# A change to a kernel

A Trainium2 kernel in raw Bass. Each change is traced through the code before it is run; then its result is given, and at the end why.

## The inputs

The reference program's inputs, by name, type and shape:

~~~text
x: float32 [16, 128, 128]
ctx_1024: float32 [16, 128, 128]
L0_attn_gamma1: float32 [128]
L0_attn_beta1: float32 [128]
L0_attn_wq: float32 [128, 16, 8]
L0_attn_wk: float32 [128, 16, 8]
L0_attn_wv: float32 [128, 16, 8]
L0_attn_wo: float32 [16, 8, 128]
L0_attn_w1: float32 [128, 512]
L0_attn_b1: float32 [512]
L0_attn_w2: float32 [512, 128]
L0_attn_b2: float32 [128]
L0_xattn_q_w: float32 [128, 128]
L0_xattn_q_b: float32 [128]
L0_xattn_kv_w: float32 [256, 128]
L0_xattn_kv_b: float32 [256]
L0_xattn_qn_w: float32 [8]
L0_xattn_qn_b: float32 [8]
L0_xattn_kn_w: float32 [8]
L0_xattn_kn_b: float32 [8]
L0_xattn_out_w: float32 [128, 128]
L0_xattn_out_b: float32 [128]
L0_ffn_W1: float32 [8, 128, 512]
L0_ffn_b1: float32 [8, 512]
L0_ffn_W2: float32 [8, 512, 128]
L0_ffn_b2: float32 [8, 128]
~~~

## The kernel

This version passes the check below. Parts that the changes do not touch are left out, as marked.

~~~python
from contextlib import ExitStack
import numpy as np
import concourse.bass as bass
from concourse import mybir
F32 = mybir.dt.float32
BF16 = mybir.dt.bfloat16
I32 = mybir.dt.int32
U32 = mybir.dt.uint32
ALU = mybir.AluOpType
ACT = mybir.ActivationFunctionType
AX = mybir.AxisListType
P = 128
B = 16
H = 16
HD = 8
GB = 4
G = B // GB
W = GB * P
NTOK = B * P
NF = 4
NE = 8
SLOTS = B + NE - 1
BLOCK = 3
REGION = NTOK + BLOCK * P
BLOCKS = NTOK // (BLOCK * P) + NE
ROW = P + 4
STAB = 0.001
LN_EXP = "natural_log_exp_and_others"
NO_TOKEN = 65536.0
TERMS_K = (0, 0, 0, 1, 1, 2)
TERMS_Q = (0, 1, 2, 0, 1, 0)
KROWS = HD * len(TERMS_K)
# ... lines 33 to 38 stand in the diff
SMALL = 224
def block_sem(n):
    return n * XS_SEMS // BLOCKS
def constants():
    i = np.arange(P)
    same = (i[:, None] // HD == i[None, :] // HD).astype(np.float32)
    d = i % 64 // 8
    feature = 16 * (i % 8) + 8 * (i // 64) + d
    permute = (i[:, None] == feature[None, :]).astype(np.float32)
    freq = 1.0 / 10000.0 ** (np.arange(0, HD, 2, dtype=np.float32) / HD)
    ang = np.arange(P, dtype=np.float32)[None, :] * freq[d // 2][:, None]
    scale = HD ** -0.5
# ... lines 51 to 55 left out
    mats = {
        "ident": np.eye(P), "center": (np.eye(P) - same / HD) @ permute,
        "mean8": permute.T @ (same / HD) @ permute, "same_head": same, "rotate": permute.T @ rot @ permute, "cos": np.cos(ang) * scale, "sin": np.sin(ang) * scale,
# ... lines 59 to 61 left out
    small[:, 0:H] = i[:, None] // HD == np.arange(H)[None, :]
# ... lines 63 to 68 left out
def decoder_layer(nc, x, ctx_in, attn_w, w1, w2, col_params, row_params, xw, eW1, eb1, eW2, eb2, consts, ones_row,
                  out):
    packed_scr = [nc.dram_tensor(f"{n}_packed_scratch", (2, HD, len(TERMS_K), HD, NTOK), BF16).ap() for n in "kq"]
    sorted_scr = nc.dram_tensor("sorted_scratch", (NE * REGION, ROW), F32).ap()
    out_rows = out.rearrange("b s e -> (b s) e")
    with ExitStack() as ctx:
        def sb(name, shape, dt=F32):
            return ctx.enter_context(nc.sbuf_tensor(name, shape, dt))
        def sem(name):
            return ctx.enter_context(nc.semaphore(name))
        X = sb("X", [P, NTOK])
        N = sb("N", [P, NTOK])
        LNT = sb("LNT", [P, NTOK])
        QP = sb("QP", [P, NTOK])
        KP = sb("KP", [P, NTOK])
        V = sb("V", [P, NTOK])
        ADD = sb("ADD", [P, NTOK])
        CTX = sb("CTX", [P, NTOK])
        KVS = sb("KVS", [P, B, P + H])
        PART = sb("PART", [P, 2, 3, W], BF16)
        QPK = sb("QPK", [P, H // 2, NTOK], BF16)
        KPK = sb("KPK", [P, H // 2, NTOK], BF16)
        EW1 = sb("EW1", [P, NE, NF * P])
        EW2 = sb("EW2", [P, NE, NF, P])
        ew1_f = EW1[:, :, :].rearrange("p e f -> p (e f)")
        ew2_f = EW2[:, :, :, :].rearrange("p e c d -> p (e c d)")
# ... lines 95 to 109 stand in the diff
        HE = kpk_f[:, BLOCK * BLOCKS * ROW:BLOCK * BLOCKS * ROW + 2 * NF * P].rearrange("p (c t) -> p c t", c=2 * NF)
        C = sb("C", [P, len(CONSTS) * P + SMALL])
        K = {n: C[:, i * P:(i + 1) * P] for i, n in enumerate(CONSTS)}
        head_mask = C[:, len(CONSTS) * P:len(CONSTS) * P + H]
        expert_no = C[:, len(CONSTS) * P + 16:len(CONSTS) * P + 16 + NE]
        token_no = C[:, len(CONSTS) * P + 32:len(CONSTS) * P + 48]
        region = C[:, len(CONSTS) * P + 48:len(CONSTS) * P + 48 + NE]
# ... lines 117 to 120 left out
        W1 = sb("W1", [P, NF * P])
        W2 = sb("W2", [P, NF, P])
# ... lines 123 to 128 left out
        rows = sb("rows", [P, 3, P])
        EB1 = sb("EB1", [P, NE, NF])
# ... lines 131 to 133 left out
        mv = sb("mv", [P, 4, B, 2])
        lnv = sb("lnv", [P, 4, B])
        rstd = sb("rstd", [P, 4, B])
        RD = sb("RD", [P, B, H])
        M = sb("M", [P, RING, H])
        NEGM = sb("NEGM", [H, RING, P], BF16)
# ... lines 140 to 145 left out
        more = V[:, 2 * W:2 * W + NE * (B - 1)].rearrange("p (e k) -> p e k", e=NE)
        cnt = V[:, 3 * W + P:3 * W + P + 6 * NE].rearrange("p (a k e) -> p a k e", a=3, k=2)
        first = sb("first", [P, 2, NE + 1])
        later = V[:, 3 * W:3 * W + BLOCKS * (NE - 1)].rearrange("p (n e) -> p n e", n=BLOCKS)
# ... lines 150 to 162 left out
        ps = ctx.enter_context(nc.psum_tensor("ps", [P, 8, W], F32))
        def cs(g):
            return slice(g * W, (g + 1) * W)
        def blk(t, b):
            return t[:, b * P:(b + 1) * P]
# ... lines 168 to 173 left out
        def var_bank(t, g):
            return (0, 0, 4, 5)[g] if t else (7 if g < G - 1 else 1)
# ... lines 176 to 179 left out
        SQ = (KQ, QP); RS = (KS, KP); NORMED = (KN, V)
# ... lines 181 to 188 left out
        ld_exp = sem("ld_exp")
# ... lines 190 to 204 left out
        s_f2 = sem("s_f2"); s_g2 = sem("s_g2"); s_y = sem("s_y")
# ... lines 206 to 208 left out
        s_kc = sem("s_kc"); s_v2 = sem("s_v2"); s_va1 = sem("s_va1"); s_vaug = sem("s_vaug")
# ... lines 210 to 225 left out
        s_sc = sem("s_sc"); s_exp = sem("s_exp"); s_pv = sem("s_pv")
        s_otc = sem("s_otc"); s_otT = sem("s_otT")
        s_rd2 = sem("s_rd2"); s_on = sem("s_on")
        s_oT = sem("s_oT"); s_oTs = sem("s_oTs"); s_pr = sem("s_pr"); s_y2 = sem("s_y2"); s_x2 = sem("s_x2")
        s_x2id = sem("s_x2id")
# ... lines 231 to 238 left out
        s_elv = sem("s_elv"); s_ers = sem("s_ers"); s_outn = sem("s_outn")
# ... lines 240 to 249 left out
        def _(sp):
            xv = x.rearrange("b s e -> s b e")
            for g in range(G):
                sp.dma_start(rows_of(X, g), xv[:, g * GB:(g + 1) * GB, :]).then_inc(ld_x[g], 16)
                if g == 0:
                    sp.dma_start(C[:, 0:2 * P], consts[:, 0:2 * P]).then_inc(ld_mats, 16)
            sp.dma_start(cols[:, 0:12], col_params).then_inc(ld_small, 16)
            sp.dma_start(CTX[:, :].rearrange("p (b e) -> p b e", b=B), ctx_in.rearrange("b s e -> s b e")).then_inc(ld_ctx, 16)
            sp.dma_start(WA[:, :, :], attn_w.rearrange("n e f -> e n f")).then_inc(ld_attn, 16)
            sp.dma_start(XW[:, :, :], xw.rearrange("n o i -> o n i")).then_inc(ld_xw, 16)
            sp.dma_start(C[:, 2 * P:], consts[:, 2 * P:]).then_inc(ld_const, 16)
            sp.dma_start(rows[:, :, :], row_params[None, :, :].to_broadcast([P, 3, P])).then_inc(ld_rows, 16)
            sp.dma_start(W1[:, :], w1).then_inc(ld_ffn, 16)
            sp.dma_start(W2[:, :, :], w2.rearrange("(c p) e -> p c e", p=P)).then_inc(ld_ffn, 16)
            for r in (KROWS, HALF + KROWS):
                sp.dma_start(KPK[r:r + 1, :, :], ones_row).then_inc(ld_ones, 16)
            def write_parts(t, g):
                for n in range(3):
                    sp.wait_ge((s_hi, s_mid, s_lo)[n][t], g + 1)
                    for m in [m for m, part in enumerate((TERMS_K, TERMS_Q)[t]) if part == n]:
# ... lines 270 to 275 stand in the diff
            for g in range(G + 1):
                if g < G:
                    write_parts(0, g)
                if g >= 1:
                    read_packed(0, g - 1)
            sp.wait_ge(s_n8[0], G)
            sp.wait_ge(s_kc, G)
            sp.wait_ge(s_v2, G)
            sp.dma_start(EB1[:, :, :], eb1).then_inc(ld_exp, 16)
            sp.dma_start(EW1[:, :, :], eW1.rearrange("e d f -> d e f")).then_inc(ld_exp, 16)
            for g in range(G):
# ... lines 287 to 293 stand in the diff
            for h in range(NE):
                sp.dma_start(sorted_scr[bass.ds(free[h], BLOCK * P), :].rearrange("(s p) r -> p s r", p=P),
                             fill[:, None, :].to_broadcast([P, BLOCK, ROW])).then_inc(s_pad, 16)
            sp.wait_ge(s_rows, 1)
            row = registers(rowi[0:1, :], mybir.EngineType.SP, 0, NE * REGION - BLOCK * P)
            sp.wait_ge(s_sort, 16 * B)
            sp.wait_ge(s_pad, 16 * NE)
            sp.wait_ge(s_sc, 4 * B)
            for n in range(BLOCKS):
                sp.dma_start(XS[:, BLOCK * n:BLOCK * (n + 1), :],
                             sorted_scr[bass.ds(row[n], BLOCK * P), :].rearrange("(s p) r -> p s r", p=P)).then_inc(s_xs[block_sem(n)], 16)
        @block.tensor
        def _(pe):
            mm = nc.tensor.matmul
            def transposes(bank, src, g, done, k=GB):
                for j in range(k):
                    last = nc.tensor.transpose(ps[:, bank, j * P:(j + 1) * P], blk(src, g * GB + j), K["ident"])
                last.then_inc(done, 1)
            def keep_clock(n):
                for _ in range(n):
                    mm(ps[:, 7, 0:P], K["ident"], K["ident"], start=True, stop=True)
            pe.wait_ge(ld_mats, 16)
            def rows_to_features(n, g):
# ... lines 317 to 319 left out
                transposes(g % 2, N, g, s_nT[n])
            def qkv(g):
# ... lines 322 to 326 left out
                mm(ps[:, 2 + g % 2, :], WQ, LNT[:, cs(g)], start=True, stop=True).then_inc(s_q, 1)
# ... lines 328 to 330 left out
                for i in range(2):
                    for j in range(GB):
                        last = mm(ps[:, 4 + 2 * (g % 2) + i, j * P:(j + 1) * P],
                                  blk(LNT, g * GB + j), (WK, WV)[i], start=True, stop=True)
# ... lines 335 to 349 left out
            for n, right in enumerate((K["center"], K["center"], K["ident"], K["ident"])):
                mm(ps[:, 3, n * P:(n + 1) * P], XW[:, n, :], right, start=True, stop=True)
            mm(ps[:, 2, 0:1], K["center"], QB, start=True, stop=True)
            mm(ps[:, 2, 1:2], K["center"], KB, start=True, stop=True).then_inc(s_prep, 1)
            def keys(g):
# ... lines 355 to 358 left out
                mm(ps[:, head_bank(0, g), :], XWT[:, 1, :], CTXT[:, cs(g)], start=True, stop=True).then_inc(s_kc, 1)
                for j in range(GB):
                    last = mm(ps[:, var_bank(0, g), j * P:(j + 1) * P], blk(CTXT, g * GB + j), XWT[:, 2, :],
                              start=True, stop=True)
                last.then_inc(s_v2, 1)
            def variances(t, g):
# ... lines 365 to 367 left out
                mm(ps[:, var_bank(t, g), :], K["mean8"], SQ[t][:, cs(g)], start=True, stop=True).then_inc(s_var[t], 1)
            pe.wait_ge(ld_const, 16)
            for g in range(G):
# ... lines 371 to 377 left out
                for j in range(GB):
                    b = g * GB + j
                    mm(ps[:, g % 2, j * P:(j + 1) * P], blk(KP, b), blk(V, b), start=True, stop=True)
                    last = mm(ps[:, 2 + g % 2, j:j + 1], blk(KP, b), K["ones"][:, 0:1], start=True, stop=True)
# ... lines 382 to 388 left out
            for g in range(G):
# ... lines 390 to 392 left out
                for j in range(GB):
                    b = g * GB + j
                    last = mm(ps[:, 4 + j // 2, (j % 2) * 2 * P:(j % 2) * 2 * P + P + H],
                              blk(QP, b), KVS[:, b, 0:P + H], start=True, stop=True)
# ... lines 397 to 401 left out
            for g in range(G):
# ... lines 403 to 407 left out
                transposes(g % 2, KP, g, s_attT)
            for g in range(G):
# ... lines 410 to 412 left out
                for j in range(GB):
                    last = mm(ps[:, 2 + g % 2, j * P:(j + 1) * P], blk(QP, g * GB + j), WO, start=True, stop=True)
# ... lines 415 to 422 left out
            def ffn1(g):
                pe.wait_ge(s_lnT[1], g + 1)
                for c in range(NF):
                    if g >= 1:
                        pe.wait_ge(s_g1, NF * (g - 1) + c + 1)
# ... lines 428 to 430 left out
                    mm(ps[:, 4 + c, :], W1[:, c * P:(c + 1) * P], LNT[:, cs(g)], start=True, stop=True).then_inc(s_f1, 1)
                    if g == 0 and c == 0:
                        variances(0, G - 1)
            def x1_T(g):
                pe.wait_ge(s_norm[2], g + 1)
                if g >= 2:
                    pe.wait_ge(s_g1, NF * G)
                transposes(x1_bank(g), N, g, s_nT[2])
            def queries(g):
# ... lines 440 to 442 left out
                mm(ps[:, head_bank(1, g), :], XWT[:, 0, :], LNT[:, cs(g)], start=True, stop=True).then_inc(s_qc, 1)
            def rotate(g):
                pe.wait_ge(s_aff[1], g + 1)
                if g == 1:
                    pe.wait_ge(s_g1, NF * G)
# ... lines 448 to 451 left out
                mm(ps[:, rot_bank(g), :], K["rotate"], V[:, cs(g)], start=True, stop=True).then_inc(s_rot, 1)
            def ffn2(g):
                pe.wait_ge(s_g1, NF * (g + 1))
# ... lines 455 to 458 left out
                for j in range(GB):
                    o = ps[:, 2 + g % 2, j * P:(j + 1) * P]
                    for c in range(NF):
                        mm(o, HT[g % 2][:, c, j * P:(j + 1) * P], W2[:, c, :], start=(c == 0), stop=False)
                    last = mm(o, K["row0"], rows[:, 0, :], start=False, stop=True)
# ... lines 464 to 470 left out
                last.then_inc(s_f2, 1)
# ... lines 472 to 508 left out
            def score_for_max(u, j):
                b, par, half = max_unit(u)
                t = slice(b * P, (b + 1) * P)
                last = mm(ps[:, u % 2, j * P:(j + 1) * P], QPK[HALF * par:HALF * par + KROWS, 4 * half + j, t],
                          KPK[HALF * par:HALF * par + KROWS, 4 * half + j, t], start=True, stop=True)
# ... lines 514 to 521 left out
            def max_T(b):
# ... lines 523 to 525 left out
                nc.tensor.transpose(ps[0:H, 7, 0:P], M[:, b % RING, :], K["ident"]).then_inc(s_mT, 1)
            def scores(u, m):
                b, par, half = unit(u)
# ... lines 529 to 540 left out
                for j in range(4):
                    last = mm(ps[:, 2 + u % 2, j * P:(j + 1) * P], KPK[HALF * par:HALF * par + KROWS + 1, 4 * half + j, t],
                              QPK[HALF * par:HALF * par + KROWS + 1, 4 * half + j, t], start=True, stop=True)
                    if j == 3:
                        last.then_inc(s_sc, 1)
                    if m < 4 * B:
                        score_for_max(m, j)
            def times_v(u):
                b, par, half = unit(u)
                pe.wait_ge(s_exp, u + 1)
                if u % 4 == 0 and b >= 2:
                    pe.wait_ge(s_otc, b - 1)
                if u == 0:
                    pe.wait_ge(s_lv[1], G)
                if u == 4:
                    pe.wait_ge(s_t2, G)
# ... lines 557 to 565 stand in the diff
                if b == 0:
                    pe.wait_ge(s_t2, 3)
                if b >= 1:
                    pe.wait_ge(s_on, b)
                if b >= GB and b % GB == 0:
# ... lines 571 to 577 stand in the diff
                pe.wait_ge(s_on, GB * (g + 1))
                transposes(4, KP, g, s_oT)
            def ranks(g):
                pe.wait_ge(s_oh, g + 1)
                b = slice(g * GB, (g + 1) * GB)
                o = ps[:, 7, 0:GB * NE]
                mm(o, K["lower"], OH[:, b, :].rearrange("p b e -> p (b e)"), start=True, stop=False)
                last = mm(o, K["ones"], CUM[:, b, :].rearrange("p b e -> p (b e)"), start=False, stop=True)
                if g == G - 1:
                    last = mm(ps[:, 7, GB * NE:(GB + 1) * NE], K["ones"], CUM[:, B, :], start=True, stop=True)
                last.then_inc(s_rank, 1)
            def project(g):
                pe.wait_ge(s_oTs, g + 1)
                pe.wait_ge(s_on, min(GB * (g + 1) + 1, B))
                for j in range(GB):
                    last = mm(ps[:, 4, j * P:(j + 1) * P], blk(QP, g * GB + j), XWT[:, 3, :], start=True, stop=True)
                last.then_inc(s_pr, 1)
            pe.wait_ge(s_g1, NF * G)
# ... lines 596 to 656 left out
                if n == 0 or block_sem(n) != block_sem(n - 1):
                    pe.wait_ge(s_xs[block_sem(n)], 16 * sum(block_sem(m) == block_sem(n) for m in range(BLOCKS)))
                if n >= 2:
                    pe.wait_ge(s_xst, n - 1)
                for j in range(BLOCK):
                    last = nc.tensor.transpose(ps[:, n % 2, j * P:(j + 1) * P], XS[:, BLOCK * n + j, 0:P], K["ident"])
                last.then_inc(s_xsT, 1)
# ... lines 664 to 670 stand in the diff
                        e = (h + c // NF) % NE
                        last = mm(ps[:, c // 2, (c % 2) * P:(c % 2 + 1) * P], EW1[:, e, (c % NF) * P:(c % NF + 1) * P],
                                  XST[:, bass.ds((t + shift[h]) * P, P)], start=True, stop=True)
                        if c % 2 == 1:
                            last.then_inc(s_h, 1)
                    pe.wait_ge(s_res, t + 1)
                    for c in range(2 * NF):
                        e = (h + c // NF) % NE
                        if c % 2 == 0:
                            pe.wait_ge(s_ha if c < NF else s_hb, t * 2 + c % NF // 2 + 1)
                        last = mm(ps[:, 4, 0:P], HE[:, c, :], EW2[:, e, c % NF, :], start=(c == 0), stop=(c == 2 * NF - 1))
                    last.then_inc(s_ye, 1)
        @block.scalar
        def _(act):
            A = nc.scalar.activation
            def inv_std(n, g, eps):
                act.wait_ge(s_mv[n], g + 1)
                b = slice(g * GB, (g + 1) * GB)
                A(lnv[:, n, b], mv[:, n, b, 1], ACT.Ln, bias=eps).then_inc(s_lnv[n], 1)
                act.wait_ge(s_lnv[n], g + 1)
                A(rstd[:, n, b], lnv[:, n, b], ACT.Exp, scale=-0.5).then_inc(s_rstd[n], 1)
# ... lines 692 to 697 left out
            def square(t, g, done_mm, bias):
                act.wait_ge(done_mm, g + 1)
                if t == 1:
                    A(V[:, cs(g)], ps[:, head_bank(t, g), :], ACT.Identity, bias=bias)
                A(SQ[t][:, cs(g)], ps[:, head_bank(t, g), :], ACT.Square, bias=bias).then_inc(s_sq[t], 1)
            def head_inv_std(t, g):
                act.wait_ge(s_var[t], g + 1)
                A(RS[t][:, cs(g)], ps[:, var_bank(t, g), :], ACT.Ln, bias=1e-6).then_inc(s_lv[t], 1)
                act.wait_ge(s_lv[t], g + 1)
                A(RS[t][:, cs(g)], RS[t][:, cs(g)], ACT.Exp, scale=-0.5).then_inc(s_rs[t], 1)
            def high_part(t, g):
# ... lines 709 to 713 left out
                nc.scalar.copy(PART[:, g % 2, 0, :], (KN, ADD)[t][:, cs(g)]).then_inc(s_hi[t], 1)
            def middle_part(t, g):
                act.wait_ge(s_r1[t], g + 1)
                nc.scalar.copy(PART[:, g % 2, 1, :], (KQ, KP)[t][:, cs(g)]).then_inc(s_mid[t], 1)
# ... lines 718 to 720 left out
            def copy_x1T(g):
                act.wait_ge(s_nT[2], g + 1)
                nc.scalar.copy(LNT[:, cs(g)], ps[:, x1_bank(g), :]).then_inc(s_lnT[2], 1)
            act.wait_ge(ld_small, 16)
            def copy_v(g):
                act.wait_ge(s_kv, 2 * g + 2)
                nc.scalar.copy(V[:, cs(g)], ps[:, 5 + 2 * (g % 2), :]).then_inc(s_v, 1)
# ... lines 728 to 735 left out
            for g in range(G):
                act.wait_ge(s_cT, g + 1)
                nc.scalar.copy(CTXT[:, cs(g)], ps[:, g % 2, :]).then_inc(s_cTs, 1)
            act.wait_ge(s_prep, 1)
            nc.scalar.copy(XWT[:, :, :].rearrange("p n e -> p (n e)"), ps[:, 3, :]).then_inc(s_xwt, 1)
            nc.scalar.copy(cols[:, 16:18], ps[:, 2, 0:2]).then_inc(s_xwt, 1)
# ... lines 742 to 747 left out
            for g in range(G):
                act.wait_ge(s_attT, g + 1)
                nc.scalar.copy(QP[:, cs(g)], ps[:, g % 2, :]).then_inc(s_attTs, 1)
# ... lines 751 to 759 left out
            for g in range(G + 1):
# ... lines 761 to 767 left out
                if g < G:
                    for c in range(NF):
                        act.wait_ge(s_f1, NF * g + c + 1)
                        if g >= 2 and c == 0:
                            act.wait_ge(s_f2, g - 1)
                        A(HT[g % 2][:, c, :], ps[:, 4 + c, :], ACT.Gelu, bias=B1C[:, c:c + 1]).then_inc(s_g1, 1)
# ... lines 774 to 785 left out
                if g >= 1:
                    act.wait_ge(s_f2, g)
# ... lines 788 to 791 left out
            def negate_max(b):
# ... lines 793 to 795 left out
                A(NEGM[:, b % RING, :], ps[0:H, 7, 0:P], ACT.Copy, scale=-1.0).then_inc(s_negm, 1)
# ... lines 797 to 810 left out
            def copy_oT(g):
                act.wait_ge(s_oT, g + 1)
                nc.scalar.copy(QP[:, cs(g)], ps[:, 4, :]).then_inc(s_oTs, 1)
            def copy_results(b):
                act.wait_ge(s_pv, 4 * (b + 1))
                if b == 0:
# ... lines 817 to 823 stand in the diff
                A(lnv[:, 3, b], mv[:, 3, b, 1], ACT.Ln, bias=1e-5).then_inc(s_elv, 1)
                act.wait_ge(s_elv, g + 1)
                A(rstd[:, 3, b], lnv[:, 3, b], ACT.Exp, scale=-0.5).then_inc(s_ers, 1)
            for u in range(4 * B):
                b, r = divmod(u, 4)
                act.wait_ge(s_sc, u + 1)
                if u >= 4:
                    act.wait_ge(s_pv, u - 3)
                A(EXPS[:, u % 4, :], ps[:, 2 + u % 2, :], ACT.Exp).then_inc(s_exp, 1)
                if u == 0:
# ... lines 834 to 842 stand in the diff
                if r == 2 and b >= 1:
                    copy_results(b - 1)
                if r == 3 and b > GB and b % GB == 1:
                    copy_oT(b // GB - 1)
                if r == 2 and b > GB and b % GB == 3:
                    inv_std_x2(b // GB - 1)
            copy_results(B - 1)
            copy_oT(G - 1)
            inv_std_x2(G - 1)
            act.wait_ge(s_cnt, 1)
            nc.scalar.preload_act_table_set(LN_EXP)
            reg = first_slots(mybir.EngineType.Activation)
# ... lines 855 to 861 stand in the diff
                act.wait_ge(s_elv, t + G + 1)
                A(emv[:, 3:4], emv[:, 2:3], ACT.Exp, scale=-0.5).then_inc(s_ers, 1)
            for h in range(NE):
                with act.Fori(reg[h], reg[h + 1]) as t:
                    for k in range(2):
                        act.wait_ge(s_h, t * 4 + k + 1)
# ... lines 868 to 874 left out
        def _(dve):
            ts, tt, stt = nc.vector.tensor_scalar, nc.vector.tensor_tensor, nc.vector.scalar_tensor_tensor
            n_st = [0]
            def mean_var(src, n, g, done):
# ... lines 879 to 882 left out
                for j in range(GB):
                    b = g * GB + j
                    dve.wait_ge(s_st, n_st[0] - GB + 1 + j)
                    last = nc.vector.bn_aggr(mv[:, n, b, :], st[:, b, :])
                last.then_inc(done, 1)
            def normalise(dst, src, n, g, ready, done):
                dve.wait_ge(ready, g + 1)
                for j in range(GB):
                    b = g * GB + j
                    last = ts(dst(b), src(b), mv[:, n, b, 0:1], rstd[:, n, b:b + 1], ALU.subtract, ALU.mult)
                last.then_inc(done, 1)
            for g in range(G + 1):
                if g < G:
                    dve.wait_ge(ld_x[g], 16)
                    mean_var(lambda b: blk(X, b), 0, g, s_mv[0])
                if g >= 1:
                    normalise(lambda b: blk(N, b), lambda b: blk(X, b), 0, g - 1, s_rstd[0], s_norm[0])
            for g in range(G):
                dve.wait_ge(s_q, g + 1)
                ts(QP[:, cs(g)], ps[:, 2 + g % 2, :], 0.0, STAB, ALU.max, ALU.add).then_inc(s_qp, 1)
                dve.wait_ge(s_kv, 2 * g + 1)
                ts(KP[:, cs(g)], ps[:, 4 + 2 * (g % 2), :], 0.0, STAB, ALU.max, ALU.add).then_inc(s_kp, 1)
            def head_norm(t, g, bias):
                dve.wait_ge(s_rs[t], g + 1)
                if t == 0:
                    stt(out=KN[:, cs(g)], in0=ps[:, head_bank(t, g), :], scalar=bias, in1=KS[:, cs(g)],
                        op0=ALU.add, op1=ALU.mult).then_inc(s_n8[t], 1)
                else:
                    tt(V[:, cs(g)], V[:, cs(g)], KP[:, cs(g)], ALU.mult).then_inc(s_n8[t], 1)
# ... lines 912 to 922 stand in the diff
                if g == 2:
                    values(0)
                dve.wait_ge(s_kvs, g + 1)
                b = slice(g * GB, (g + 1) * GB)
                tt(KVS[:, b, 0:P], bank_rows(g % 2), K["same_head"][:, None, :].to_broadcast([P, GB, P]), ALU.mult)
                tt(KVS[:, b, P:P + H], ps[:, 2 + g % 2, 0:GB][:, :, None].to_broadcast([P, GB, H]),
                   head_mask[:, None, :].to_broadcast([P, GB, H]), ALU.mult).then_inc(s_kvsm, 1)
            head_norm(0, 0, KBC)
            for g in range(G):
# ... lines 932 to 934 left out
                for i in range(2):
                    o = ps[:, 4 + i, :].rearrange("p (b e) -> p b e", b=2)
                    b = slice(g * GB + 2 * i, g * GB + 2 * i + 2)
                    nc.vector.reciprocal(RD[:, b, :], o[:, :, P:P + H]).then_inc(s_rd1, 1)
                for j in range(GB):
# ... lines 940 to 942 left out
                    last = tt(blk(KP, b).rearrange("p (h d) -> p h d", d=HD), o.rearrange("p (h d) -> p h d", d=HD),
                              RD[:, b, :][:, :, None].to_broadcast([P, H, HD]), ALU.mult)
                last.then_inc(s_att, 1)
            head_norm(0, 1, KBC)
            for g in range(G):
# ... lines 948 to 950 left out
                tt(ADD[:, cs(g)], ps[:, 2 + g % 2, :], X[:, cs(g)], ALU.add).then_inc(s_add, 1)
                dve.wait_ge(s_add, g + 1)
                mean_var(lambda b: blk(ADD, b), 1, g, s_mv[1])
            for g in range(G):
                normalise(lambda b: blk(N, b), lambda b: blk(ADD, b), 1, g, s_rstd[1], s_norm[1])
            head_norm(0, 2, KBC)
            values(3)
            head_norm(0, 3, KBC)
            def first_sum(g):
                dve.wait_ge(s_g2, g + 1)
                dve.wait_ge(s_2x, g + 1)
                tt(LNT[:, cs(g)], LNT[:, cs(g)], X[:, cs(g)], ALU.add).then_inc(s_y, 1)
                dve.wait_ge(s_y, g + 1)
# ... lines 964 to 973 stand in the diff
            first_sum(0)
            normalise_x1(0)
            first_sum(1)
            head_norm(1, 0, QBC)
            normalise_x1(1)
            add_rotation(0)
# ... lines 980 to 982 left out
            add_rotation(1)
            first_sum(3)
            def maxima(u):
                b, r = divmod(u, 4)
                par, half = 1 - r % 2, r // 2
                dve.wait_ge(s_sm, u + 1)
                if r == 0 and b >= RING:
                    dve.wait_ge(s_mT, b - RING + 1)
                c = par * 8 + half * 4
# ... lines 992 to 1010 stand in the diff
                steps[0] += 1
                ins.then_inc(s_rt, 1)
                dve.wait_ge(s_rt, steps[0])
            def whole_parts(g):
                bs = slice(g * GB, (g + 1) * GB)
                dve.wait_ge(s_x2, g + 1)
                SUM, MAG, NEAR, UP = (rt[:, i, bs] for i in range(4))
                step(tt(SUM, X2[:, bs, 0], X2[:, bs, 1], ALU.add))
                step(stt(out=MAG, in0=SUM, scalar=-1.0, in1=SUM, op0=ALU.mult, op1=ALU.max))
# ... lines 1020 to 1022 left out
                step(tt(NEAR, NEAR, UP, ALU.subtract))
            def experts(g):
# ... lines 1025 to 1027 left out
                step(ts(NEG, SUM, 0.0, -2.0, ALU.is_lt, ALU.mult))
                step(stt(out=HH, in0=NEG, scalar=1.0, in1=NEAR, op0=ALU.add, op1=ALU.mult))
                step(ts(HH, HH, 32.0, None, ALU.add))
                step(nc.vector.tensor_copy(whole, HH))
                step(ts(mod, whole, NE - 1, None, ALU.bitwise_and))
                step(nc.vector.tensor_copy(HH, mod))
                step(tt(OH[:, bs, :], HH[:, :, None].to_broadcast([P, GB, NE]), expert_no[:, None, :].to_broadcast([P, GB, NE]),
                        ALU.is_equal))
            def count_experts(g):
                dve.wait_ge(s_oh, g)
                for b in range(g * GB, (g + 1) * GB - 1):
                    step(tt(CUM[:, b + 1, :], CUM[:, b, :], OH[:, b, :], ALU.add))
                b = (g + 1) * GB - 1
                tt(CUM[:, b + 1, :], CUM[:, b, :], OH[:, b, :], ALU.add).then_inc(s_oh, 1)
                dve.wait_ge(s_oh, g + 1)
            def place(g):
# ... lines 1044 to 1048 left out
                tt(rank[:, :, :], ps[:, 7, 0:GB * NE].rearrange("p (b e) -> p b e", e=NE), OH[:, bs, :],
                   ALU.mult).then_inc(s_ranked, 1)
                dve.wait_ge(s_ranked, g + 1)
                step(nc.vector.tensor_reduce(HH, rank[:, :, :], AX.X, ALU.add))
# ... lines 1053 to 1056 left out
                    normalise_x1(3)
                if u == 5:
                    head_norm(1, 2, QBC)
                if u == 8:
                    head_norm(1, 3, QBC)
            add_rotation(2)
            for u in range(4 * B):
# ... lines 1064 to 1070 stand in the diff
                if r == 3 and b > GB and b % GB == 2:
# ... lines 1072 to 1079 stand in the diff
            attention_rows(B - 1)
            add_x1(G - 1)
            mean_var(lambda b: blk(N, b), 3, G - 1, s_y2)
            place(G - 2)
            normalise_x2(G - 1)
            whole_parts(G - 1)
# ... lines 1086 to 1090 left out
            step(tt(more[:, :, :], free[:, :, None].to_broadcast([P, NE, B - 1]), thresholds, ALU.is_gt))
            nc.vector.tensor_reduce(cnt[:, 0, 0, :], more[:, :, :], AX.X, ALU.add)
            step(nc.vector.tensor_reduce(cnt[:, 0, 1, :], more[:, :, BLOCK - 1:B - 1:BLOCK], AX.X, ALU.add))
            nc.vector.memset(first[:, :, :], 0.0)
            step(ts(cnt[:, 0, :, :], cnt[:, 0, :, :], 1.0, None, ALU.add))
            step(ts(skip[:, :], cnt[:, 0, 1, 0:NE - 1], -float(BLOCK * P), float(REGION), ALU.mult, ALU.add))
            c = 0
            for d in (1, 2, 4):
                n = c % 2 + 1
                nc.vector.tensor_copy(cnt[:, n, :, 0:d], cnt[:, c, :, 0:d])
                step(tt(cnt[:, n, :, d:NE], cnt[:, c, :, d:NE], cnt[:, c, :, 0:NE - d], ALU.add))
                c = n
            step(nc.vector.tensor_copy(first[:, :, 1:NE + 1], cnt[:, c, :, :]))
            step(tt(later[:, :, :], block_no[:, :, None].to_broadcast([P, BLOCKS, NE - 1]),
                    first[:, 1, 1:NE][:, None, :].to_broadcast([P, BLOCKS, NE - 1]), ALU.is_ge))
            step(tt(later[:, :, :], later[:, :, :], skip[:, None, :].to_broadcast([P, BLOCKS, NE - 1]), ALU.mult))
            step(nc.vector.tensor_reduce(blk_row[:, 0, :], later[:, :, :], AX.X, ALU.add))
            step(stt(out=blk_row[:, 0, :], in0=block_no, scalar=float(BLOCK * P), in1=blk_row[:, 0, :], op0=ALU.mult, op1=ALU.add))
            step(stt(out=blk_row[:, 1, :], in0=block_no, scalar=first[:, 1, NE:NE + 1], in1=blk_row[:, 0, :], op0=ALU.is_lt, op1=ALU.mult))
            nc.vector.tensor_copy(rowi[:, :], blk_row[:, 1, :]).then_inc(s_rows, 1)
# ... lines 1111 to 1117 stand in the diff
            reg = first_slots(mybir.EngineType.DVE)
            def slot_norm(t):
                dve.wait_ge(s_ers, t + G + 1)
                dve.wait_ge(s_out, t * 16 + 16)
                dve.wait_ge(s_next, t + 1)
                nc.vector.tensor_copy(tok_u[:, :], tok_next[:, :])
                ts(OUTN[:, :], RES[:, 0, :], emv[:, 0:1], emv[:, 3:4], ALU.subtract, ALU.mult).then_inc(s_outn, 1)
            for h in range(NE):
                with dve.Fori(reg[h], reg[h + 1]) as t:
                    for k in range(2):
                        dve.wait_ge(s_h, t * 4 + k + 3)
                        for c in (2 * k, 2 * k + 1):
                            last = ts(HE[:, NF + c, :], ps[:, 2 + k, (c % 2) * P:(c % 2 + 1) * P], EB1[:, (h + 1) % NE, c:c + 1], 0.0, ALU.add, ALU.max)
# ... lines 1131 to 1135 left out
                    stt(out=RES[:, 0, :], in0=ps[:, 4, 0:P], scalar=0.5, in1=XBS[:, :], op0=ALU.mult, op1=ALU.add).then_inc(s_res, 1)
                    dve.wait_ge(s_res, t + 2)
                    nc.vector.bn_stats(est[:, :], RES[:, 0, :]).then_inc(s_est, 1)
                    dve.wait_ge(s_cnt, 1)
                    dve.wait_ge(s_est, t + 1)
                    nc.vector.bn_aggr(emv[:, 0:2], est[:, :]).then_inc(s_emv, 1)
            slot_norm(reg[NE])
# ... lines 1143 to 1149 stand in the diff
            def low(t, g, src, rest):
                pool.wait_ge(s_hi[t], g + 1)
                tt(rest[:, cs(g)], src[:, cs(g)], PART[:, g % 2, 0, :], ALU.subtract).then_inc(s_r1[t], 1)
                pool.wait_ge(s_mid[t], g + 1)
                tt(PART[:, g % 2, 2, :], rest[:, cs(g)], PART[:, g % 2, 1, :], ALU.subtract).then_inc(s_lo[t], 1)
            def key_parts(g):
                pool.wait_ge(s_n8[0], g + 1)
                ts(KN[:, cs(g)], KN[:, cs(g)], KNW, KNB, ALU.mult, ALU.add).then_inc(s_aff[0], 1)
# ... lines 1158 to 1160 left out
            for g in range(G):
                pool.wait_ge(s_add, g + 1)
                tt(X[:, cs(g)], X[:, cs(g)], ADD[:, cs(g)], ALU.add).then_inc(s_2x, 1)
            key_parts(2)
            key_parts(3)
            def x1_plus_bias(g):
                pool.wait_ge(s_norm[2], g + 1)
                tt(rows_of(X, g), rows_of(N, g), rows[:, 2, :][:, None, :].to_broadcast([P, GB, P]), ALU.add).then_inc(s_x1b, 1)
            def query_affine(g):
                pool.wait_ge(s_n8[1], g + 1)
                ts(V[:, cs(g)], V[:, cs(g)], QNW, QNB, ALU.mult, ALU.add).then_inc(s_aff[1], 1)
                pool.wait_ge(s_aff[1], g + 1)
                tt(rows_of(ADD, g), rows_of(V, g), K["cos"][:, None, :].to_broadcast([P, GB, P]), ALU.mult).then_inc(s_t1, 1)
# ... lines 1174 to 1176 left out
            low(1, 0, ADD, KP)
            query_affine(1)
            low(1, 1, ADD, KP)
            query_affine(2)
            query_affine(3)
            low(1, 2, ADD, KP)
            low(1, 3, ADD, KP)
# ... lines 1184 to 1187 left out
            pool.wait_ge(s_f2, G)
            nc.gpsimd.tensor_copy(X2[:, :, P:ROW], token_no[:, :, None].to_broadcast([P, B, ROW - P])).then_inc(s_x2id, 1)
            pool.wait_ge(s_qc, G)
            pool.dma_start(EB2, eb2[None, :, :].to_broadcast([P, NE, P])).then_inc(s_out, 16)
            pool.wait_ge(s_out, 16)
            tt(EB2P[:, 0:NE - 1, :], EB2[:, 0:NE - 1, :], EB2[:, 1:NE, :], ALU.add)
            tt(EB2P[:, NE - 1, :], EB2[:, NE - 1, :], EB2[:, 0, :], ALU.add).then_inc(s_eb2, 1)
            pool.wait_ge(s_eb2, 1)
            ts(EB2P[:, :, :], EB2P[:, :, :], 0.5, 1.0, ALU.mult, ALU.mult).then_inc(s_eb2, 1)
            pool_steps = [0]
            def pool_step(ins):
# ... lines 1199 to 1204 stand in the diff
                whole = rti[:, 0, bs]
                pool.wait_ge(s_x2, g + 1)
                pool_step(tt(SUM, X2[:, bs, 0], X2[:, bs, 1], ALU.add))
                pool_step(ts(SIGN, SUM, 0.0, 2.0, ALU.is_ge, ALU.mult))
                pool_step(ts(SIGN, SIGN, -1.0, 1.0, ALU.add, ALU.mult))
                pool_step(tt(MAG, SUM, SIGN, ALU.mult))
                pool_step(nc.gpsimd.tensor_copy(whole, MAG))
                pool_step(nc.gpsimd.tensor_copy(NEAR, whole))
                pool_step(tt(UP, NEAR, MAG, ALU.subtract))
                pool_step(ts(UP, UP, 0.0, 1.0, ALU.is_gt, ALU.mult))
                pool_step(tt(NEAR, NEAR, UP, ALU.subtract))
                pool_step(tt(HH, NEAR, SIGN, ALU.mult))
                pool_step(ts(MAG, HH, 1.0 / NE, 4.0, ALU.mult, ALU.add))
                pool_step(nc.gpsimd.tensor_copy(whole, MAG))
                pool_step(nc.gpsimd.tensor_copy(NEAR, whole))
                pool_step(tt(MAG, MAG, NEAR, ALU.subtract))
                pool_step(ts(UP, MAG, 0.0, float(NE), ALU.is_lt, ALU.mult))
                pool_step(ts(MAG, MAG, float(NE), 1.0, ALU.mult, ALU.mult))
                pool_step(tt(HH, MAG, UP, ALU.add))
                pool_step(tt(OH[:, bs, :], HH[:, :, None].to_broadcast([P, GB, NE]), expert_no[:, None, :].to_broadcast([P, GB, NE]),
                             ALU.subtract))
                pool_step(ts(OH[:, bs, :], OH[:, bs, :], 0.0, 1.0, ALU.is_equal, ALU.mult))
                if g == 0:
                    pool_step(nc.gpsimd.tensor_copy(CUM[:, 0, :], region))
                for b in range(g * GB, (g + 1) * GB - 1):
                    pool_step(tt(CUM[:, b + 1, :], CUM[:, b, :], OH[:, b, :], ALU.add))
                b = (g + 1) * GB - 1
                tt(CUM[:, b + 1, :], CUM[:, b, :], OH[:, b, :], ALU.add).then_inc(s_oh, 1)
                pool.wait_ge(s_oh, g + 1)
            def scatter(g):
# ... lines 1235 to 1246 stand in the diff
            pool.wait_ge(s_cnt, 1)
            pool.wait_ge(s_eb2, 2)
            last_row = pool.to_reg(NTOK - 1)
            reg = first_slots(mybir.EngineType.Pool)
            shift = places(mybir.EngineType.Pool)
            nc.gpsimd.memset(tok_next[:, :], int(NO_TOKEN)).then_inc(s_next, 1)
# ... lines 1253 to 1258 left out
            for h in range(NE):
                with pool.Fori(reg[h], reg[h + 1]) as t:
                    pool.wait_ge(s_res, t + 1)
                    tt(XBS[:, :], XS[:, bass.ds(t + shift[h], 1), 0:P].rearrange("p a e -> p (a e)"), EB2P[:, h, :], ALU.add).then_inc(s_xb, 1)
# ... lines 1263 to 1267 left out
def kernel(**inputs):
# ... lines 1269 to 1278 left out
    def per_unit(v):
        return _np.moveaxis(v.reshape(v.shape[:-1] + (NF, P)), -1, 0)
# ... lines 1281 to 1289 left out
    give("in_col_params_dram", _np.stack(
        [a["L0_attn_gamma1"], a["L0_attn_beta1"], a["L0_xattn_q_b"], kv_b[:P]]
        + [per_head(a[f"L0_xattn_{n}"]) for n in ("qn_w", "qn_b", "kn_w", "kn_b")]
        + list(a["L0_attn_b1"].reshape(NF, P)), 1))
    give("in_row_params_dram", _np.stack([a["L0_attn_b2"], kv_b[P:], a["L0_xattn_out_b"]]))
    kv_w = a["L0_xattn_kv_w"]
    place = _np.arange(H)
    head = 8 * (place % 4 // 2) + 2 * (place // 4) + place % 2
    out_w = a["L0_xattn_out_w"].reshape(P, H, HD)[:, head].reshape(P, P)
# ... lines 1299 to 1304 left out
    give("in_ones_dram", _np.ones((1, H // 2, NTOK), _mybir.dt.np(BF16)))
# ... lines 1306 to 1309 left out
~~~

## The check

Each version is built for the chip and then run in the instruction-level simulator with its race detector on. The run must end, and the outputs must be finite and agree with the reference within bounds. A version can fail by a data race, a semaphore race, a deadlock, NaN or inf, wrong values, a read of memory that it has not written, or a refusal by the build. The simulator fills memory that was never written with NaN and refuses most reads of bytes that still belong to an earlier tile.

## Change 1, to the kernel above

~~~diff
--- before.py
+++ after.py
@@ -33,6 +33,7 @@
 LEAD = 12
 RING = 4
 TILE = 32
+PAIR = 3 * (HD + 1)
 HALF = 64
 CONSTS = ("ident", "center", "mean8", "same_head", "rotate", "cos", "sin", "lower", "ones", "row0")
 XS_SEMS = 5
@@ -95,15 +96,15 @@
         KN = ew1_f[:, 0:NTOK]
         KQ = ew1_f[:, NTOK:2 * NTOK]
         KS = ew2_f[:, 0:NTOK]
-        HT = [ew2_f[:, NTOK:2 * NTOK].rearrange("p (c w) -> p c w", c=NF),
-              KVS[:, :, :].rearrange("p b e -> p (b e)")[:, 0:NF * W].rearrange("p (c w) -> p c w", c=NF)]
-        VA = sb("VA", [P, B * H * (HD + 1) + TILE])
-        VAUG = VA[:, 0:B * H * (HD + 1)].rearrange("p (b h d) -> p b h d", b=B, h=H)
-        OT = V[:, 0:2 * W].rearrange("p (r w) -> p r w", r=2)
+        VA = [sb("VA", [P, B // 2 * H // 2 * PAIR + TILE]), ew2_f[:, NTOK:NTOK + B // 2 * H // 2 * PAIR + TILE]]
+        VAUG = [t[:, 0:B // 2 * H // 2 * PAIR].rearrange("p (b i d) -> p b i d", b=B // 2, i=H // 2) for t in VA]
+        OT = V[:, 0:W].rearrange("p (r w) -> p r w", r=2)
         EXPS = CTX[:, :].rearrange("p (r w) -> p r w", r=4)
         qpk_f = QPK[:, :, :].rearrange("p i t -> p (i t)").bitcast(F32)
         kpk_f = KPK[:, :, :].rearrange("p i t -> p (i t)").bitcast(F32)
         CTXT = qpk_f[:, 4096:6144]
+        HT = [qpk_f.rearrange("p (c w) -> p c w", c=NF)[:, :, NTOK // 8:NTOK // 8 + W],
+              KVS[:, :, :].rearrange("p b e -> p (b e)")[:, 0:NF * W].rearrange("p (c w) -> p c w", c=NF)]
         X2 = KVS[:, :, 0:ROW]
         XS = kpk_f[:, 0:BLOCK * BLOCKS * ROW].rearrange("p (s r) -> p s r", r=ROW)
         XST = qpk_f[:, 0:BLOCK * BLOCKS * P]
@@ -270,6 +271,8 @@
                         sp.dma_start(packed_scr[t][:, :, m, :, cs(g)].rearrange("r d i s -> (r d) i s"), PART[:, g % 2, n, :]).then_inc(s_scr[t][g % 2], 16)
             def read_packed(t, g):
                 sp.wait_ge(s_scr[t][g % 2], 16 * len(TERMS_K) * (g // 2 + 1))
+                if t == 1 and g == 1:
+                    sp.wait_ge(s_f2, 3)
                 for r in range(2):
                     sp.dma_start((KPK, QPK)[t][HALF * r:HALF * r + KROWS, :, cs(g)],
                                  packed_scr[t][r].rearrange("d m i s -> (d m) i s")[:, :, cs(g)]).then_inc(s_pack[t][g], 16)
@@ -287,7 +290,10 @@
                 write_parts(1, g)
                 read_packed(1, g)
             sp.wait_ge(s_f2, G)
-            sp.dma_start(EW2[:, :, :, :], eW2.rearrange("e (c p) d -> p e c d", p=P)).then_inc(ld_exp, 16)
+            eW2_rows = eW2.rearrange("e (c p) d -> p e c d", p=P)
+            sp.dma_start(EW2[:, 0:NE // 2, :, :], eW2_rows[:, 0:NE // 2]).then_inc(ld_exp, 16)
+            sp.wait_ge(s_pv, 4 * B)
+            sp.dma_start(EW2[:, NE // 2:NE, :, :], eW2_rows[:, NE // 2:NE]).then_inc(ld_exp, 16)
             sp.wait_ge(s_fillm, 2)
             sp.wait_ge(s_free, 1)
             free = registers(cnti[0:1, 0, 0:NE], mybir.EngineType.SP, 0, (NE - 1) * REGION + NTOK)
@@ -557,9 +563,9 @@
                 if u == 0:
                     pe.wait_ge(s_vaug, G)
                 for j in range(4):
-                    c = (b * H + 2 * (4 * half + j) + par) * (HD + 1)
-                    last = mm(ps[TILE * j:TILE * (j + 1), 5 + b % 2, (u % 4) * P:(u % 4 + 1) * P], VA[:, c:c + TILE],
-                              EXPS[:, u % 4, j * P:(j + 1) * P], start=True, stop=True)
+                    c = (b % 8 * 8 + 4 * half + j) * PAIR + par * (HD + 1)
+                    last = mm(ps[TILE * j:TILE * (j + 1), 5 + b % 2, half * P:(half + 1) * P], VA[b // 8][:, c:c + TILE],
+                              EXPS[:, u % 4, j * P:(j + 1) * P], start=(par == 0), stop=(par == 1))
                 last.then_inc(s_pv, 1)
             def results_T(b):
                 pe.wait_ge(s_otc, b + 1)
@@ -571,7 +577,7 @@
                     pe.wait_ge(s_oTs, b // GB)
                 if b > GB and b % GB == 1:
                     pe.wait_ge(s_y, G + b // GB)
-                for j in range(4):
+                for j in range(2):
                     last = nc.tensor.transpose(ps[:, 4, j * P:(j + 1) * P], OT[:, b % 2, j * P:(j + 1) * P], K["ident"])
                 last.then_inc(s_otT, 1)
             def rows_T(g):
@@ -664,7 +670,7 @@
             pe.wait_ge(s_xst, BLOCKS)
             pe.wait_ge(s_exp, 4 * B)
             pe.wait_ge(s_on, B)
-            pe.wait_ge(ld_exp, 16 * 3)
+            pe.wait_ge(ld_exp, 16 * 4)
             for h in range(NE):
                 with pe.Fori(reg[h], reg[h + 1]) as t:
                     for c in range(2 * NF):
@@ -817,7 +823,7 @@
                     act.wait_ge(s_qh, 2)
                 if b >= 2:
                     act.wait_ge(s_otT, b - 1)
-                nc.scalar.copy(OT[:, b % 2, :], ps[:, 5 + b % 2, :]).then_inc(s_otc, 1)
+                nc.scalar.copy(OT[:, b % 2, :], ps[:, 5 + b % 2, 0:2 * P]).then_inc(s_otc, 1)
             def inv_std_x2(g):
                 act.wait_ge(s_y2, g + 1)
                 b = slice(g * GB, (g + 1) * GB)
@@ -834,9 +840,9 @@
                     high_part(1, 2)
                 if u == 2:
                     middle_part(1, 2)
-                if u == 3:
+                if u == 4:
                     high_part(1, 3)
-                if u == 6:
+                if u == 7:
                     middle_part(1, 3)
                 if r == 1 and b + 2 < B:
                     negate_max(b + 2)
@@ -855,7 +861,7 @@
             for n in range(BLOCKS):
                 act.wait_ge(s_xsT, n + 1)
                 nc.scalar.copy(XST[:, BLOCK * n * P:BLOCK * (n + 1) * P], ps[:, n % 2, 0:BLOCK * P]).then_inc(s_xst, 1)
-            act.wait_ge(ld_exp, 16 * 3)
+            act.wait_ge(ld_exp, 16 * 4)
             def slot_inv_std(t):
                 act.wait_ge(s_emv, t + 1)
                 A(emv[:, 2:3], emv[:, 1:2], ACT.Ln, bias=1e-5).then_inc(s_elv, 1)
@@ -912,11 +918,15 @@
             def values(g):
                 dve.wait_ge(s_v2, g + 1)
                 for j in range(GB):
-                    last = tt(VAUG[:, g * GB + j, :, 0:HD], ps[:, var_bank(0, g), j * P:(j + 1) * P].rearrange("p (h d) -> p h d", d=HD),
-                              rows[:, 1, :].rearrange("p (h d) -> p h d", d=HD), ALU.add)
+                    b = g * GB + j
+                    for a in range(2):
+                        c = 2 * a * (HD + 1)
+                        last = tt(VAUG[b // 8][:, b % 8, :, c:c + HD],
+                                  ps[:, var_bank(0, g), j * P:(j + 1) * P].rearrange("p (i a d) -> p i a d", a=2, d=HD)[:, :, a, :],
+                                  rows[:, 1, :].rearrange("p (i a d) -> p i a d", a=2, d=HD)[:, :, a, :], ALU.add)
                 last.then_inc(s_vaug, 1)
             dve.wait_ge(ld_const, 16)
-            dve.wait_ge(s_va1, 1)
+            dve.wait_ge(s_va1, 6)
             dve.wait_ge(ld_rows, 16)
             dve.wait_ge(s_xwt, 2)
             for g in range(G):
@@ -964,10 +974,13 @@
                 mean_var(lambda b: blk(LNT, b), 2, g, s_mv[2])
             def normalise_x1(g):
                 normalise(lambda b: blk(N, b), lambda b: blk(LNT, b), 2, g, s_rstd[2], s_norm[2])
-            def add_rotation(g):
+            def times_sin(g):
                 dve.wait_ge(s_rot, g + 1)
                 tt(QP[:, cs(g)].rearrange("p (b s) -> p b s", b=GB), bank_rows(rot_bank(g)),
                    K["sin"][:, None, :].to_broadcast([P, GB, P]), ALU.mult).then_inc(s_t2, 1)
+            def add_rotation(g):
+                if g < G - 1:
+                    times_sin(g)
                 dve.wait_ge(s_t1, g + 1)
                 dve.wait_ge(s_t2, g + 1)
                 tt(ADD[:, cs(g)], ADD[:, cs(g)], QP[:, cs(g)], ALU.add).then_inc(s_qh, 1)
@@ -992,19 +1005,17 @@
                 nc.vector.tensor_reduce(M[:, b % RING, c:c + 4], bank_rows(u % 2), AX.X, ALU.max).then_inc(s_max, 1)
             def attention_rows(b):
                 dve.wait_ge(s_otT, b + 1)
-                o = ps[:, 4, :].rearrange("p (h d) -> p h d", h=H)
-                nc.vector.reciprocal(RD[:, b, :], o[:, :, HD]).then_inc(s_rd2, 1)
+                o = ps[:, 4, 0:2 * P].rearrange("p (i x) -> p i x", x=TILE)[:, :, 0:2 * (HD + 1)].rearrange("p (f j) (a d) -> p f j a d", f=2, a=2)
+                nc.vector.reciprocal(RD[:, b, :].rearrange("p (f j a) -> p f j a", f=2, j=4), o[:, :, :, :, HD]).then_inc(s_rd2, 1)
                 dve.wait_ge(s_rd2, b + 1)
-                tt(blk(KP, b).rearrange("p (j r d) -> p r j d", j=4, r=4), o[:, :, 0:HD].rearrange("p (r j) d -> p r j d", r=4),
-                   RD[:, b, :].rearrange("p (r j) -> p r j", r=4)[:, :, :, None].to_broadcast([P, 4, 4, HD]), ALU.mult).then_inc(s_on, 1)
+                tt(blk(KP, b).rearrange("p (j f a d) -> p f j a d", j=4, f=2, a=2), o[:, :, :, :, 0:HD],
+                   RD[:, b, :].rearrange("p (f j a) -> p f j a", f=2, j=4)[:, :, :, :, None].to_broadcast([P, 2, 4, 2, HD]), ALU.mult).then_inc(s_on, 1)
             def add_x1(g):
                 dve.wait_ge(s_pr, g + 1)
                 dve.wait_ge(s_x1b, g + 1)
                 tt(N[:, cs(g)], ps[:, 4, :], X[:, cs(g)], ALU.add).then_inc(s_y, 1)
                 dve.wait_ge(s_y, G + g + 1)
             def normalise_x2(g):
-                if g == 0:
-                    dve.wait_ge(s_x2id, 1)
                 normalise(lambda b: X2[:, b, 0:P], lambda b: blk(N, b), 3, g, s_ers, s_x2)
             steps = [0]
             def step(ins):
@@ -1064,7 +1075,9 @@
                 b, r = divmod(u, 4)
                 if u + LEAD < 4 * B:
                     maxima(u + LEAD)
-                if u == 1:
+                if u == 2:
+                    times_sin(3)
+                if u == 3:
                     add_rotation(3)
                 if r == 1 and b >= 2:
                     attention_rows(b - 2)
@@ -1072,8 +1085,6 @@
                     add_x1(b // GB - 1)
                 if r == 0 and b > GB and b % GB == 3:
                     mean_var(lambda b: blk(N, b), 3, b // GB - 1, s_y2)
-                if r == 3 and b > GB and b % GB == 3:
-                    normalise_x2(b // GB - 1)
                 if r == 0 and b > 2 * GB and b % GB == 2:
                     place(b // GB - 2)
             attention_rows(B - 2)
@@ -1111,7 +1122,7 @@
             step(stt(out=cnt[:, 0, 0, :], in0=first[:, 1, 0:NE], scalar=float(BLOCK), in1=first[:, 0, 0:NE], op0=ALU.mult, op1=ALU.subtract))
             nc.vector.tensor_copy(shifti[:, :], cnt[:, 0, 0, :])
             nc.vector.tensor_copy(cnti[:, 1, :], first[:, 0, :]).then_inc(s_cnt, 1)
-            dve.wait_ge(ld_exp, 16 * 3)
+            dve.wait_ge(ld_exp, 16 * 4)
             dve.wait_ge(s_cnt, 1)
             nc.vector.memset(RES[:, 0, :], 0.0).then_inc(s_res, 1)
             nc.vector.memset(emv[:, :], 0.0).then_inc(s_emv, 1)
@@ -1143,7 +1154,13 @@
         @block.gpsimd
         def _(pool):
             ts, tt = nc.gpsimd.tensor_scalar, nc.gpsimd.tensor_tensor
-            nc.gpsimd.memset(VA[:, :], 1.0).then_inc(s_va1, 1)
+            nc.gpsimd.memset(VA[0][:, :], 0.0).then_inc(s_va1, 1)
+            nc.gpsimd.memset(VA[1], 0.0).then_inc(s_va1, 1)
+            pool.wait_ge(s_va1, 2)
+            for n in range(2):
+                for a in range(2):
+                    c = 2 * a * (HD + 1) + HD
+                    nc.gpsimd.memset(VAUG[n][:, :, :, c:c + 1], 1.0).then_inc(s_va1, 1)
             pool.wait_ge(s_prep, 1)
             nc.gpsimd.memset(fill[:, 0:P], 0.0).then_inc(s_fillm, 1)
             nc.gpsimd.memset(fill[:, P:ROW], NO_TOKEN).then_inc(s_fillm, 1)
@@ -1199,6 +1216,12 @@
                 pool_steps[0] += 1
                 ins.then_inc(s_rt_pool, 1)
                 pool.wait_ge(s_rt_pool, pool_steps[0])
+            def normalise_rows(g):
+                pool.wait_ge(s_ers, g + 1)
+                for j in range(GB):
+                    b = g * GB + j
+                    last = ts(X2[:, b, 0:P], blk(N, b), mv[:, 3, b, 0:1], rstd[:, 3, b:b + 1], ALU.subtract, ALU.mult)
+                last.then_inc(s_x2, 1)
             def route(g):
                 bs = slice(g * GB, (g + 1) * GB)
                 SUM, MAG, NEAR, UP, SIGN, HH = (rt[:, i, bs] for i in range(6))
@@ -1235,12 +1258,17 @@
                 pool.wait_ge(s_pos, g + 1)
                 pool.wait_ge(s_x2, g + 1)
                 for b in range(g * GB, (g + 1) * GB):
+                    if g < 2:
+                        pool.wait_ge(s_on, b + 10)
                     pool.indirect_dma_start(sorted_scr, bass.IndirectOffsetOnAxis(ap=posu[:, b:b + 1], axis=0),
                                             X2[:, b, :], None).then_inc(s_sort, 16)
+            normalise_rows(0)
             route(0)
             scatter(0)
+            normalise_rows(1)
             route(1)
             scatter(1)
+            normalise_rows(2)
             route(2)
             scatter(2)
             scatter(3)
~~~

### Trace

**Step 1. Hunks, in order.**
1. `PAIR` = 27.
2. `VA` becomes two buffers. The second is `ew2_f[:, 2048:3808]`. `OT` halves to V columns 0..511. `HT[0]` moves into `qpk_f`.
3. `read_packed(1, 1)` gains a wait `s_f2 >= 3`.
4. EW2 loads in halves, the second after `s_pv >= 64`; `ld_exp` targets go to 64 (hunks 7, 10 and 16).
5. `times_v` accumulates two parities in `half * P`. `results_T` does 2 transposes.
6. The `OT` copy narrows to 256 columns.
7. ACT parts for group 3 move to u = 4 and 7.
8. `values` writes both VAUG halves; DVE waits `s_va1 >= 6`.
9. `times_sin` is split out, `attention_rows` gets new views, and `normalise_x2` loses its `s_x2id` wait and, for g < 3, its calls.
10. Pool gets five more memsets, `normalise_rows`, and a wait on `s_on` in `scatter`.

**Step 2. VA bounds and contents.** 64 pairs × 27 = 1728, plus 32 gives 1760. The view ends at 2048 + 1760 = 3808, inside 4096. In `times_v`, the largest c is 63·27 + 9 = 1710, ending at 1742. A pair holds values 0..7, one at 8, zeros 9..17, values 18..25, one at 26. Parity 0 reads from 0, so output rows 0..8 are the even head and rows 9..17 zero. Parity 1 reads from 9, so rows 0..8 are zero and rows 9..17 the odd head. Rows 18..31 are finite leftovers, unread by `[:, :, 0:2 * (HD + 1)]`. The memsets increment `s_va1` 2 + 4 = 6 times, matching the DVE wait, and `pool.wait_ge(s_va1, 2)` sees only the first two.

**Step 3. Accumulation: does a second start clear an open group?** `unit` is left out. The old output mapping plus the host line `head = 8 * (place % 4 // 2) + 2 * (place // 4) + place % 2` gives half = r // 2, par = r % 2. Units then run start, add on half 0, then start, add on half 1. The Trainium skill's PSUM page says a start clears the written bits of the bank in the written quadrants. Half 0 is already complete when half 1 starts, and its data stays. This holds.

**Step 4. Result layout.** Transposed column = half·128 + 32j + x, which is `(f j)` then `(a d)`. Destination place 4j + 2f + a means head 8f + 2j + a, the same as the host's. The product has four free dimensions as written, but out merges a,d (strides 8,1), in0 merges f,j (128 = 4·32) and in1 merges f,j,a. Each reduces to at most three. Whether the builder merges per operand is not printed; a small risk of refusal remains.

**Step 5. HT[0] in QPK.** It takes fp32 columns 2048c + 256..767, which is bf16 tokens 512..1535 of i = 2c, i.e. groups 1 and 2. `read_packed(1, 0)` writes tokens 0..511 and is disjoint. Group 1 waits `s_f2 >= 3`, and HT[0]'s last reader is `ffn2(2)`, the third increment. CTXT (4096..6143) meets only c = 2. Its Gelu waits for the third f1 matmul, which PE issues after `variances(0, G - 1)`, itself dependent on `keys(3)`. PE matmuls finish in order, so that overlap is closed.

**Step 6. EW2 halves.** The first half overlays KS under the old wait. The second overlays VA[1], last read by unit 63, and `sp.wait_ge(s_pv, 4 * B)` covers it. There are four increments of 16 on `ld_exp`, and all three waiters ask 64.

**Step 7. Rotation.** `times_sin(3)` runs at DVE u = 2 after `maxima(14)`. `times_v(4)` waits `s_t2 >= 4`, which does not block units 0..3. `add_rotation(3)` at u = 3 precedes what ACT wants at u = 4. No cycle is visible.

**Step 8. s_x2 now has two producers. Can DVE's increment satisfy Pool's wait?** DVE increments it in `normalise_x2(3)`, after `place(2)`. That needs ranks(2), hence `s_oh >= 3`, which Pool signals in `route(2)` after waiting `s_x2 >= 3`. Pool's three increments are therefore done first. The removed `s_x2id` wait covered token columns that Pool itself writes earlier. A later Pool instruction's completion needs all cores, each of which runs its share in order, so `s_x2 >= 1` covers them.

**Step 9. The new wait `pool.wait_ge(s_on, b + 10)`.** Who raises `s_on`? The printed producer is `attention_rows(b)`, once per call. The calls are b = 0..13 in the loop (`if r == 1 and b >= 2`), then 14 and 15, for 16 in all. PE's `min(GB * (g + 1) + 1, B)` agrees that B is the top.
For g = 0 the waits are 10, 11, 12, 13. For g = 1, b = 4..7 gives 14, 15, 16, 17. The last value, 17, is above 16. Pool would stop before the scatter of block 7 for ever.

**Step 10. Is there an even earlier stop?** DVE calls `place` at r = 0 when b = 10 (`place(0)`) and b = 14 (`place(1)`). Before `place(1)`, at u = 56, the last attention call was at b = 13, r = 1, namely `attention_rows(11)`, so `s_on` = 12. `place(1)` reads `ps[:, 7, 0:GB * NE]` from `ranks(1)`, which has `pe.wait_ge(s_oh, g + 1)` = 2. Pool raises the second `s_oh` in `route(1)`, after `scatter(0)`, whose fourth block waits `s_on >= 13`. That thirteenth increment is `attention_rows(12)`, at u = 57, behind `place(1)` on DVE. The wait lines of `place` are left out, but its operand must come from ranks(1). The cycle is DVE → PE ranks → Pool route(1) → Pool scatter(0) → DVE.

**Step 11. Does `scatter(0)` get as far as that wait?** `place(0)` at b = 10 needs `route(0)`, which needs `normalise_rows(0)` and `s_ers >= 1`. ACT gives that at b = 7, r = 2. `scatter(0)` passes waits 10, 11 and 12, then stalls on 13.

**Step 12. Weighing.** The layout, overlays, counts and `s_x2` ordering trace clean. Two stalls stand in the new `s_on` wait. One is the cycle through `place(1)`. The other is a threshold of 17 against 16 increments, which holds on every schedule. The per-operand dimension merge is a minor build risk. The forecast is that the run stops without finishing.

Verdict before the run: it deadlocks (chance of passing: 3 in 100).

### Result

The version deadlocked.

~~~text
DeadlockException: Deadlock detected!
simulate(): machine quiescent with 13 timeline(s) still parked — deadlock:
  Core 0: DVE waits for PE, PE waits for PL, PL waits for DVE.
  The program has branches, so an instruction said to be still to come may never run.
  Core 0: DVE is stuck at I-4245 (EventSemaphore, just before kernel.py:1060): s_rank (Sem223) is 1 and must be >= 2. PE I-2004 (Matmult, kernel.py:591) would add 1, but comes 1 instruction after I-2003, where PE is stuck; 2 more instructions would add to it.
  Core 0: PE is stuck at I-2003 (Matmult, kernel.py:590): s_oh (Sem222) is 1 and must be >= 2. PL I-5051 (TensorTensor, kernel.py:1255) would add 1, but comes 28 instructions after I-4999, where PL is stuck; 2 more instructions would add to it.
  Core 0: PL is stuck at I-4999 (RegisterMove, just before kernel.py:1263): s_on (Sem213) is 12 and must be >= 13. DVE I-4254 (TensorTensor, kernel.py:1011) would add 1, but comes 5 instructions after I-4245, where DVE is stuck; 3 more instructions would add to it.
  Core 0: SP is stuck at I-172 (DMACopy, kernel.py:296): s_pv (Sem209) is 54 and must be >= 64. PE I-2015 (Matmult, kernel.py:567) would add 1, but comes 10 instructions after I-2003, where PE is stuck; 9 more instructions would add to it.
  Core 0: ACT is stuck at I-3255 (EventSemaphore, just before kernel.py:838): s_sc (Sem207) is 56 and must be >= 57. PE I-2010 (Matmult, kernel.py:548) would add 1, but comes 6 instructions after I-2003, where PE is stuck; 7 more instructions would add to it.
~~~

## Trying a fix

Step 10 found this cycle: DVE waits for `s_rank` 2, PE for `s_oh` 2, and Pool for `s_on` 13 at 12. Step 9's 17 against 16 is the same slip. The offset must keep Pool's targets within the attention rows preceding the next route: 10 and 14.

~~~diff
--- before.py
+++ after.py
@@ -1260,5 +1260,5 @@
                 for b in range(g * GB, (g + 1) * GB):
                     if g < 2:
-                        pool.wait_ge(s_on, b + 10)
+                        pool.wait_ge(s_on, b + 7)
                     pool.indirect_dma_start(sorted_scr, bass.IndirectOffsetOnAxis(ap=posu[:, b:b + 1], axis=0),
                                             X2[:, b, :], None).then_inc(s_sort, 16)
~~~

The targets become 7..10 and 11..14. In the passing kernel `normalise_x2(1)` and `normalise_x2(2)`, which fed `route(1)` and `route(2)`, already followed `attention_rows(9)` and `attention_rows(13)`. The waits therefore add no order that the old one lacked, wherever PE calls `ranks(2)`. The scatters keep their own position and row waits. The remaining risk is a race or a wrong value in the expert phase or second EW2 load, which the stopped run never reached. Chance of passing: 84 in 100.

The patched version passed the check.

The pass confirms that targets 7..10 and 11..14 complete with right values and no reported race; the patched version was not run on a chip. The patch cures the fault and keeps part of the pacing, with each threshold three attention rows lower than asked. `place(0)` and `place(1)` stand behind `attention_rows(7)` and `attention_rows(11)` on DVE. If `place` raises `s_pos`, whose line is left out, the first two new waits of each group (7, 8 and 11, 12) hold nothing back beyond `s_pos`, and only the last two pace the scatters. "The waits therefore add no order that the old one lacked" is false: the third and fourth scatters of group 0 now wait for `attention_rows(8)` and `attention_rows(9)`, and those of group 1 for `attention_rows(12)` and `attention_rows(13)`. The next route gains none. "The offset must keep Pool's targets within" 10 and 14 is too strict for the first group: `s_on` had already reached 12 when the three engines stopped, so a highest target of 12 there would not have closed the reported cycle. For the second group the limit also depends on where PE calls `ranks(2)`, which is left out.

## Why change 1 failed

The deciding rule comes from the code and the message: each engine runs its stream in order, and each of the three waits needs an increment that stands behind another of them. Before the change, `scatter` waited only on `s_pos` and `s_x2`, so nothing in `scatter(0)` or `scatter(1)` depended on attention rows behind `place(1)`. Those are real semaphore waits, so a chip would hang too (not run).

The trace in hindsight. The forecast was right. Step 10 decided it, and step 11 names the exact wait, 13, that the message prints.

Step 9's second fault, 17 against 16 increments, is real arithmetic, but the failing run never reached it. The patched version does not have it, since its highest target is 14 of 16.

Step 10 inferred `place`'s wait from its operand because the lines are left out; the message confirms `s_rank` >= 2. Steps 3 and 5 rested on the left-out body of `unit` and left-out waits. The build went through, which settles step 4's doubt about merged dimensions. The patched version's pass also supports the layout and overlays, though no run tested those hunks alone.

To carry over. When a wait is added to one engine's stream, find where the awaited increment stands on its own engine, and check that nothing before it there needs, directly or through another engine, work queued behind the new wait; then compare the highest threshold with the total number of increments.
